# Three-layer SAGE graph convolution with a top-2 mixture-of-experts block, written with explicit semaphores: table preparation, gather ring, one-hot segment sums, dense stages

A Trainium2 kernel in raw Bass, reviewed for correctness before it was run.

## The reference

~~~python
import numpy as np
import jax
import jax.numpy as jnp
def _softmax(x, axis=-1):
    return jax.nn.softmax(x, axis=axis)
def _gelu(x):
    return jax.nn.gelu(x, approximate=True)
def _silu(x):
    return jax.nn.silu(x)
def _sigmoid(x):
    return jax.nn.sigmoid(x)
def _layernorm(x, axis=-1, eps=1e-05):
    m = jnp.mean(x, axis=axis, keepdims=True)
    v = jnp.var(x, axis=axis, keepdims=True)
    return (x - m) / jnp.sqrt(v + eps)
def _scatter_add(tgt, idx, src, axis=0):
    return tgt.at[idx].add(src)
def _segment_sum(src, seg, n):
    return jax.ops.segment_sum(src, seg, n)
kernel_name = 'mk_gnn_ffn_d1_gnn_r8_2d5070'
def setup_inputs(seed: int=0):
    np.random.seed(seed)
    _w = jnp.asarray
    def _rec_inputs():
        import jax
        import jax.numpy as jnp
        _gk = jax.random.key(seed)
        x = -0.0003713 + 1 * jax.random.normal(jax.random.fold_in(_gk, 1), (12500, 256), jnp.float32)
        _s = jax.random.randint(jax.random.fold_in(_gk, 2), (100000,), 0, 12500, jnp.int32)
        _d = jax.random.randint(jax.random.fold_in(_gk, 3), (100000,), 0, 12500, jnp.int32)
        _loop = jnp.arange(12500, dtype=jnp.int32)
        src = jnp.concatenate([_s, _d, _loop])
        dst = jnp.concatenate([_d, _s, _loop])
        _o = jnp.argsort(dst, stable=True)
        src = src[_o]
        dst = dst[_o]
        return (x, src, dst)
    x, src, dst = _rec_inputs()
    def _L0_gnn_setup():
        import jax, jax.numpy as jnp
        import numpy as np
        N_NODES = 6250
        N_EDGES = 100000
        D_IN = 256
        D_HID = 256
        D_OUT = 256
        def _sage_conv(x, src, dst, Wl, bl, Wr, num_nodes):
            msg = x[src]
            agg = jax.ops.segment_sum(msg, dst, num_segments=num_nodes)
            deg = jax.ops.segment_sum(jnp.ones((src.shape[0],), x.dtype), dst, num_segments=num_nodes)
            mean = agg / jnp.maximum(deg, 1.0)[:, None]
            return jnp.einsum('nd,od->no', mean, Wl) + bl + jnp.einsum('nd,od->no', x, Wr)
        key = jax.random.key(seed)
        ks = jax.random.split(key, 12)
        x = jax.random.normal(ks[0], (N_NODES, D_IN), dtype=jnp.float32)
        edge_index = jax.random.randint(ks[1], (2, N_EDGES), 0, N_NODES, dtype=jnp.int32)
        def lin(k, dout, din):
            return jax.random.normal(k, (dout, din), dtype=jnp.float32) * (1.0 / np.sqrt(din))
        return {'x': x, 'edge_index': edge_index, 'W1l': lin(ks[2], D_HID, D_IN), 'b1l': jnp.zeros((D_HID,), jnp.float32), 'W1r': lin(ks[3], D_HID, D_IN), 'W2l': lin(ks[4], D_HID, D_HID), 'b2l': jnp.zeros((D_HID,), jnp.float32), 'W2r': lin(ks[5], D_HID, D_HID), 'W3l': lin(ks[6], D_OUT, D_HID), 'b3l': jnp.zeros((D_OUT,), jnp.float32), 'W3r': lin(ks[7], D_OUT, D_HID)}
    _L0_gnn_all = _L0_gnn_setup()
    _L0_gnn_in = {k: v for k, v in _L0_gnn_all.items() if k in ('W1l', 'b1l', 'W1r', 'W2l', 'b2l', 'W2r', 'W3l', 'b3l', 'W3r')}
    del _L0_gnn_all
    def _L0_ffn_setup():
        import jax, jax.numpy as jnp
        import numpy as np
        E, D, H, TOP_K = (6, 256, 256, 2)
        ROUTER_H = D // 2
        key = jax.random.key(seed)
        ks = jax.random.split(key, 12)
        s = 1.0 / np.sqrt(D)
        sh = 1.0 / np.sqrt(H)
        sr = 1.0 / np.sqrt(ROUTER_H)
        return {'features': jax.random.normal(ks[0], (8, 512, D), dtype=jnp.float32), 'router_w1': jax.random.uniform(ks[1], (D, ROUTER_H), jnp.float32, -s, s), 'router_b1': jnp.zeros((ROUTER_H,), jnp.float32), 'router_w2': jax.random.uniform(ks[2], (ROUTER_H, E), jnp.float32, -sr, sr), 'router_b2': jnp.zeros((E,), jnp.float32), 'expert_w1': jax.random.uniform(ks[3], (E, D, H), jnp.float32, -s, s), 'expert_b1': jnp.zeros((E, H), jnp.float32), 'expert_w2': jax.random.uniform(ks[4], (E, H, H), jnp.float32, -sh, sh), 'expert_b2': jnp.zeros((E, H), jnp.float32), 'expert_w3': jax.random.uniform(ks[5], (E, H, D), jnp.float32, -sh, sh), 'expert_b3': jnp.zeros((E, D), jnp.float32)}
    _L0_ffn_all = _L0_ffn_setup()
    _L0_ffn_in = {k: v for k, v in _L0_ffn_all.items() if k in ('router_w1', 'router_b1', 'router_w2', 'router_b2', 'expert_w1', 'expert_b1', 'expert_w2', 'expert_b2', 'expert_w3', 'expert_b3')}
    del _L0_ffn_all
    return {'x': x, 'src': src, 'dst': dst, 'L0_gnn_W1l': _L0_gnn_in['W1l'], 'L0_gnn_b1l': _L0_gnn_in['b1l'], 'L0_gnn_W1r': _L0_gnn_in['W1r'], 'L0_gnn_W2l': _L0_gnn_in['W2l'], 'L0_gnn_b2l': _L0_gnn_in['b2l'], 'L0_gnn_W2r': _L0_gnn_in['W2r'], 'L0_gnn_W3l': _L0_gnn_in['W3l'], 'L0_gnn_b3l': _L0_gnn_in['b3l'], 'L0_gnn_W3r': _L0_gnn_in['W3r'], 'L0_ffn_router_w1': _L0_ffn_in['router_w1'], 'L0_ffn_router_b1': _L0_ffn_in['router_b1'], 'L0_ffn_router_w2': _L0_ffn_in['router_w2'], 'L0_ffn_router_b2': _L0_ffn_in['router_b2'], 'L0_ffn_expert_w1': _L0_ffn_in['expert_w1'], 'L0_ffn_expert_b1': _L0_ffn_in['expert_b1'], 'L0_ffn_expert_w2': _L0_ffn_in['expert_w2'], 'L0_ffn_expert_b2': _L0_ffn_in['expert_b2'], 'L0_ffn_expert_w3': _L0_ffn_in['expert_w3'], 'L0_ffn_expert_b3': _L0_ffn_in['expert_b3']}
def reference(x, src, dst, L0_gnn_W1l, L0_gnn_b1l, L0_gnn_W1r, L0_gnn_W2l, L0_gnn_b2l, L0_gnn_W2r, L0_gnn_W3l, L0_gnn_b3l, L0_gnn_W3r, L0_ffn_router_w1, L0_ffn_router_b1, L0_ffn_router_w2, L0_ffn_router_b2, L0_ffn_expert_w1, L0_ffn_expert_b1, L0_ffn_expert_w2, L0_ffn_expert_b2, L0_ffn_expert_w3, L0_ffn_expert_b3):
    import jax
    import jax.numpy as jnp
    def _L0_gnn_ref(x, edge_index, W1l, b1l, W1r, W2l, b2l, W2r, W3l, b3l, W3r):
        import jax, jax.numpy as jnp
        import numpy as np
        N_NODES = 6250
        N_EDGES = 100000
        D_IN = 256
        D_HID = 256
        D_OUT = 256
        def _sage_conv(x, src, dst, Wl, bl, Wr, num_nodes):
            msg = x[src]
            agg = jax.ops.segment_sum(msg, dst, num_segments=num_nodes)
            deg = jax.ops.segment_sum(jnp.ones((src.shape[0],), x.dtype), dst, num_segments=num_nodes)
            mean = agg / jnp.maximum(deg, 1.0)[:, None]
            return jnp.einsum('nd,od->no', mean, Wl) + bl + jnp.einsum('nd,od->no', x, Wr)
        src, dst = (edge_index[0], edge_index[1])
        n = x.shape[0]
        h = _sage_conv(x, src, dst, W1l, b1l, W1r, n)
        h = jax.nn.relu(h)
        h = _sage_conv(h, src, dst, W2l, b2l, W2r, n)
        h = jax.nn.relu(h)
        h = _sage_conv(h, src, dst, W3l, b3l, W3r, n)
        return h
    def _L0_ffn_ref(features, router_w1, router_b1, router_w2, router_b2, expert_w1, expert_b1, expert_w2, expert_b2, expert_w3, expert_b3):
        import jax, jax.numpy as jnp
        import numpy as np
        E, D, H, TOP_K = (6, 256, 256, 2)
        ROUTER_H = D // 2
        rh = jax.nn.relu(features @ router_w1 + router_b1)
        expert_logits = jax.nn.softmax(rh @ router_w2 + router_b2, axis=-1)
        top_w, top_i = jax.lax.top_k(expert_logits, TOP_K)
        routing_weights = jax.nn.softmax(top_w, axis=-1)
        h1 = jax.nn.relu(jnp.einsum('bsd,edh->bseh', features, expert_w1) + expert_b1)
        h2 = jax.nn.relu(jnp.einsum('bseh,ehf->bsef', h1, expert_w2) + expert_b2)
        expert_out = jnp.einsum('bsef,efo->bseo', h2, expert_w3) + expert_b3
        sel = jnp.take_along_axis(expert_out, top_i[:, :, :, None], axis=2)
        combined = jnp.sum(sel * routing_weights[..., None], axis=2)
        return combined
    edge_index = jnp.stack([src, dst])
    x = x + _L0_gnn_ref(_layernorm(x, axis=-1), edge_index, L0_gnn_W1l, L0_gnn_b1l, L0_gnn_W1r, L0_gnn_W2l, L0_gnn_b2l, L0_gnn_W2r, L0_gnn_W3l, L0_gnn_b3l, L0_gnn_W3r)
    x = x + _L0_ffn_ref(_layernorm(x, axis=-1)[None], L0_ffn_router_w1, L0_ffn_router_b1, L0_ffn_router_w2, L0_ffn_router_b2, L0_ffn_expert_w1, L0_ffn_expert_b1, L0_ffn_expert_w2, L0_ffn_expert_b2, L0_ffn_expert_w3, L0_ffn_expert_b3)[0]
    return x
_drawn_inputs = setup_inputs
def setup_inputs(seed=0):
    import zlib
    import numpy as np
    out = dict(_drawn_inputs(seed))
    spreads = {'L0_gnn_b1l': (0.0, 0.1),
     'L0_gnn_b2l': (0.0, 0.1),
     'L0_gnn_b3l': (0.0, 0.1),
     'L0_ffn_router_b1': (0.0, 0.1),
     'L0_ffn_router_b2': (0.0, 0.1),
     'L0_ffn_expert_b1': (0.0, 0.8),
     'L0_ffn_expert_b2': (0.0, 0.358),
     'L0_ffn_expert_b3': (0.0, 0.1)}
    factors = {}
    for name, (base, spread) in spreads.items():
        noise = np.random.default_rng([zlib.crc32(name.encode()), seed]).standard_normal(out[name].shape)
        drawn = base * np.exp(spread * noise) if base else spread * noise
        out[name] = jnp.asarray(drawn.astype(out[name].dtype))
    for name, factor in factors.items():
        out[name] = (out[name] * factor).astype(out[name].dtype)
    return out
~~~

## The kernel

A first version; none has passed the check yet.

The kernel projects node features first (`x@Wl` as messages, `x@Wr+b` as a rest term). It then sums messages over destination-sorted edges by multiplying gathered rows with one-hot matrices and adding each product into an SBUF accumulator whose extra column counts the degree. A schedule of 1764 (edge tile, node tile) steps is computed on the chip from each edge tile's first destination. The rows arrive through an 18-slot ring of indirect DMAs. The last layer fuses residual, layer norm, router, top-2 gates and six experts per pair of node tiles.

~~~python
from contextlib import ExitStack
import concourse.bass as bass
from concourse import mybir
F32 = mybir.dt.float32
I32 = mybir.dt.int32
U32 = mybir.dt.uint32
I16 = mybir.dt.int16
ALU = mybir.AluOpType
ACT = mybir.ActivationFunctionType
AX = mybir.AxisListType
P = 128
N = 12500
E = 212500
D = 256
DC = D // P
NT = -(-N // P)
NP = NT // 2
ET = -(-E // P)
STEPS = 36
STEPS_ALL = NP * STEPS
KB = -(-STEPS_ALL // P)
KPAD = KB * P
EB = -(-ET // P)
EPAD = EB * P
LAYERS = 3
ROW = D + 1
RING = 18
THIRD = 12
CLAIM = 3
HOTS = 6
AHEAD = 4
BANKS = 3
NE = 6
FAR = 14000
FIRST_SLOT = 8
assert NT == 2 * NP and STEPS_ALL >= ET + NT - 1
assert STEPS % RING == STEPS % HOTS == STEPS % BANKS == STEPS % THIRD == 0
assert FAR - P * (STEPS_ALL + AHEAD - ET) >= P and FAR < 2 ** 15 and FAR >= P * NT
PV_DIAG = 3
PV_ROWS = PV_DIAG + EB + -(-EB // 4) + KB + 2
PV_PLACE = PV_ROWS + 2
PV_ALL = PV_PLACE + 3 * KB
V_INPUT, V_MEAN, V_LAST = 3, 3, 21
HOTS_ALL = STEPS_ALL + AHEAD
def build(nc, x, edges, tile_first, wconv, bconv, rw1, rb1, rw2, rb2, w1, b1, w2, b2, w3, b3, out):
    msgs = [nc.dram_tensor(f"messages_{j}", (NT * P, D), F32, kind="Internal").ap() for j in range(2)]
    rest = nc.dram_tensor("rest", (NT * P, D), F32, kind="Internal").ap()
    step_tile_dram = nc.dram_tensor("step_tile_dram", (1, KPAD), I16, kind="Internal").ap()
    def rows(a):
        return a.rearrange("(t p) d -> p t d", p=P)
    with ExitStack() as ctx:
        def sb(name, shape, dt=F32):
            return ctx.enter_context(nc.sbuf_tensor(name, shape, dt))
        def ps(name, shape):
            return ctx.enter_context(nc.psum_tensor(name, shape, F32))
        def sem(name):
            return ctx.enter_context(nc.semaphore(name))
        sums = sb("sums", [P, NT * ROW])
        ring = sb("ring", [P, RING, ROW])
        hot = sb("hot", [P, HOTS, P])
        index_tab = sb("index_tab", [P, KPAD], I16)
        local_tab = sb("local_tab", [P, KPAD], I16)
        place = sb("place", [1, KPAD], I16)
        index = sb("index", [P, STEPS], I32)
        ident = sb("ident", [P, P])
        iota_col = sb("iota_col", [P, P])
        ones = sb("ones", [P, P])
        eps = sb("eps", [P, 1])
        wc = sb("wc", [P, LAYERS, DC, 2 * D])
        bc = sb("bc", [P, LAYERS, D])
        w1s = sb("w1s", [P, NE, DC, D])
        w2s = sb("w2s", [P, NE, DC, D])
        w3s = sb("w3s", [P, NE, DC, D])
        b1s = sb("b1s", [P, NE, DC])
        b2s = sb("b2s", [P, NE, DC])
        b3s = sb("b3s", [NE, D])
        rw1s = sb("rw1s", [P, DC, P])
        rb1s = sb("rb1s", [P, 1])
        rw2s = sb("rw2s", [P, NE])
        rb2s = sb("rb2s", [P, NE])
        stats = sb("stats", [P, 2, 6])
        mv = sb("mv", [P, 2, 2])
        std = sb("std", [P, 2])
        rstd = sb("rstd", [P, 2])
        inv = sb("inv", [P, 2])
        u = sb("u", [P, 2, D])
        hT = sb("hT", [P, DC, 2 * P])
        msg_out = sb("msg_out", [P, 2, D])
        rest_out = sb("rest_out", [P, 2, D])
        rest_in = sb("rest_in", [P, 2, D])
        x_in = rest_out
        y = msg_out
        rh = sb("rh", [P, 2 * P])
        h1 = wc[:, 1, :, :].rearrange("p a (b n) -> p a b n", b=DC)
        h2 = wc[:, 2, :, :].rearrange("p a (b n) -> p a b n", b=DC)
        sm = sb("sm", [P, 2, 8])
        prob = sb("prob", [P, 2, 8])
        top = sb("top", [P, 2, 8])
        top_at = sb("top_at", [P, 2, 8], U32)
        at = sb("at", [P, 2, 8])
        col = sb("col", [P, 8, 2])
        pick = sb("pick", [P, 2, 2, NE])
        gate = sb("gate", [P, 2, NE])
        gateT = sb("gateT", [NE, 2 * P])
        part = [ps(f"part{b}", [P, 512]) for b in range(BANKS)]
        turn = ps("turn", [P, 2, DC, P])
        wide = [ps(f"wide{b}", [P, 512]) for b in range(2)]
        narrow = [ps(f"narrow{b}", [P, 2, D]) for b in range(2)]
        const_in = sem("const_in")
        x_loaded = sem("x_loaded")
        weights_in = sem("weights_in")
        first_in = sem("first_in")
        tab_rows_in = sem("tab_rows_in")
        place_out = sem("place_out")
        place_in = sem("place_in")
        msg_stored = [sem(f"msg_stored{t}") for t in range(2)]
        rest_stored = [sem(f"rest_stored{t}") for t in range(2)]
        rest_loaded = [sem(f"rest_loaded{t}") for t in range(2)]
        xin_loaded = [sem(f"xin_loaded{t}") for t in range(2)]
        out_stored = [sem(f"out_stored{t}") for t in range(2)]
        gathered = [sem(f"gathered{r}") for r in range(RING)]
        consts_made = sem("consts_made")
        prep_v = sem("prep_v")
        prep_t = sem("prep_t")
        vseq = sem("vseq")
        index_staged = sem("index_staged")
        hot_made = sem("hot_made")
        step_done = sem("step_done")
        added = sem("added")
        ve_passed = sem("ve_passed")
        gp_passed = sem("gp_passed")
        u_made = [sem(f"u_made{t}") for t in range(2)]
        turned = sem("turned")
        hT_made = [sem(f"hT_made{t}") for t in range(2)]
        multiplied = [sem(f"multiplied{t}") for t in range(2)]
        msg_made = [sem(f"msg_made{t}") for t in range(2)]
        rest_made = [sem(f"rest_made{t}") for t in range(2)]
        rest_used = [sem(f"rest_used{t}") for t in range(2)]
        var_made = sem("var_made")
        std_made = sem("std_made")
        router = sem("router")
        rh_made = sem("rh_made")
        shifted = sem("shifted")
        exped = sem("exped")
        gate_made = sem("gate_made")
        gateT_made = sem("gateT_made")
        unit_done = sem("unit_done")
        hid_made = [sem(f"hid_made{b}") for b in range(2)]
        mixed = sem("mixed")
        U_L1, U_L2, U_OUT = 0, 1, 2
        UNITS = [(U_L1, 0), (U_L1, 1), (U_L2, 0), (U_L1, 2), (U_L2, 1), (U_OUT, 0), (U_L1, 3), (U_L2, 2), (U_OUT, 1),
                 (U_L1, 4), (U_L2, 3), (U_OUT, 2), (U_L1, 5), (U_L2, 4), (U_OUT, 3), (U_L2, 5), (U_OUT, 4), (U_OUT, 5)]
        HIDDEN = [n for n in UNITS if n[0] != U_OUT]
        NU, NH = len(UNITS), len(HIDDEN)
        ef = sb("ef", [P, EB])
        ei = sb("ei", [P, EB], I32)
        ecount = sb("ecount", [P, KB])
        kvec = sb("kvec", [P, KB])
        kd = sb("kd", [P, KB])
        kd128 = sb("kd128", [P, KB])
        erow = sb("erow", [P, KB], I32)
        placei = sb("placei", [P, KB], I16)
        base_all = ring[:, :, :].rearrange("p a b -> p (a b)")[:, 0:EPAD]
        count_scr = ring[:, :, :].rearrange("p a b -> p (a b)")[:, EPAD:2 * EPAD]
        tab_rows = sb("tab_rows", [P, 2, 2 * P], I32)
        base_banks = part + wide[0:1]
        tab_f = rest_in
        def load_weights(sp):
            for c in range(DC):
                sp.dma_start(wc[:, :, c, :], wconv[:, c * P:(c + 1) * P, :].rearrange("l p n -> p l n")).then_inc(weights_in, 16)
        block = ctx.enter_context(nc.Block())
        def layer_base(layer):
            return layer * STEPS_ALL
        @block.sync
        def _(sp):
            sp.dma_start(ei[:, :], tile_first).then_inc(first_in, 16)
            load_weights(sp)
            sp.dma_start(bc[:, :, :], bconv.rearrange("(a l) d -> a l d", a=1).to_broadcast([P, LAYERS, D])).then_inc(weights_in, 16)
            CH = NT // 7
            for c in range(7):
                sp.dma_start(sums[:, :].rearrange("p (t w) -> p t w", w=ROW)[:, c * CH:(c + 1) * CH, 0:D],
                             rows(x)[:, c * CH:(c + 1) * CH, :]).then_inc(x_loaded, 16)
            for s, d in ((w1s, w1), (w2s, w2), (w3s, w3)):
                for c in range(DC):
                    sp.dma_start(s[:, :, c, :], d[:, c * P:(c + 1) * P, :].rearrange("e p n -> p e n")).then_inc(const_in, 16)
            sp.dma_start(rw1s[:, :, :], rw1.rearrange("(c p) n -> p c n", p=P)).then_inc(const_in, 16)
            sp.dma_start(rw2s[:, :], rw2).then_inc(const_in, 16)
            sp.dma_start(b3s[:, :], b3).then_inc(const_in, 16)
            sp.dma_start(rb2s[:, :], rb2.rearrange("(a d) -> a d", a=1).to_broadcast([P, NE])).then_inc(const_in, 16)
            sp.dma_start(rb1s[:, :], rb1.rearrange("(d a) -> d a", a=1)).then_inc(const_in, 16)
            sp.dma_start(b1s[:, :, :], b1).then_inc(const_in, 16)
            sp.dma_start(b2s[:, :, :], b2).then_inc(const_in, 16)
            sp.wait_ge(prep_v, PV_PLACE)
            with nc.allow_non_contiguous_dma(reason="KPAD elements, once"):
                sp.dma_start(step_tile_dram.rearrange("a (m p) -> p (a m)", p=P), placei[:, :]).then_inc(place_out, 16)
            sp.wait_ge(place_out, 16)
            sp.dma_start(place[:, :], step_tile_dram).then_inc(place_in, 16)
            def store_products(stage, q, t):
                for made, buf, stored, to in ((msg_made, msg_out, msg_stored, msgs[stage % 2]), (rest_made, rest_out, rest_stored, rest)):
                    sp.wait_ge(made[t], stage * NP + q + 1)
                    sp.dma_start(rows(to)[:, bass.ds(2 * q + t, 1), :], buf[:, t:t + 1, :]).then_inc(stored[t], 16)
            def load_rest(layer, q, t):
                sp.wait_ge(rest_used[t], layer * NP + q)
                sp.dma_start(rest_in[:, t:t + 1, :], rows(rest)[:, bass.ds(2 * q + t, 1), :]).then_inc(rest_loaded[t], 16)
                if layer == LAYERS - 1:
                    sp.dma_start(x_in[:, t:t + 1, :], rows(x)[:, bass.ds(2 * q + t, 1), :]).then_inc(xin_loaded[t], 16)
            def store_out(q, t):
                sp.wait_ge(mixed, q * (NE + 1) + NE + 1)
                sp.dma_start(rows(out)[:, bass.ds(2 * q + t, 1), :], y[:, t:t + 1, :]).then_inc(out_stored[t], 16)
            with sp.Fori(0, NP) as q:
                for t in range(2):
                    store_products(0, q, t)
            for layer in range(LAYERS):
                for t in range(2):
                    sp.wait_ge(rest_stored[t], 16 * NP * (layer + 1))
                with sp.Fori(0, NP) as q:
                    for t in range(2):
                        load_rest(layer, q, t)
                    for t in range(2):
                        if layer < LAYERS - 1:
                            store_products(layer + 1, q, t)
                        else:
                            store_out(q, t)
            for t in range(2):
                sp.wait_ge(msg_stored[t], 16 * NP * LAYERS)
                sp.wait_ge(out_stored[t], 16 * NP)
        @block.gpsimd
        def _(gp):
            gp.iota(iota_col[:, :], [[1, P]], base=0, channel_multiplier=0, allow_small_or_imprecise_dtypes=True).then_inc(consts_made, 1)
            gp.iota(ident[:, :], [[1, P]], base=0, channel_multiplier=-1, allow_small_or_imprecise_dtypes=True).then_inc(consts_made, 1)
            gp.iota(ef[:, :], [[P, EB]], base=0, channel_multiplier=1, allow_small_or_imprecise_dtypes=True).then_inc(consts_made, 1)
            gp.iota(kvec[:, :], [[P, KB]], base=0, channel_multiplier=1, allow_small_or_imprecise_dtypes=True).then_inc(consts_made, 1)
            gp.memset(ones[:, :], 1.0).then_inc(consts_made, 1)
            gp.memset(eps[:, :], 1e-5).then_inc(consts_made, 1)
            gp.memset(prob[:, :, :], -1.0).then_inc(consts_made, 1)
            gp.wait_ge(prep_v, PV_ROWS)
            for m in range(KB):
                if m >= 2:
                    gp.wait_ge(prep_v, PV_PLACE + 3 * (m - 1))
                gp.indirect_dma_start(tab_rows[:, m % 2, :], None, edges, bass.IndirectOffsetOnAxis(ap=erow[:, m:m + 1], axis=0)).then_inc(tab_rows_in, 16)
                gp.wait_ge(tab_rows_in, 16 * (m + 1))
            gp.memset(ring[:, :, D:ROW], 1.0).then_inc(consts_made, 1)
            def gather(layer, i, n):
                if n % THIRD == 0:
                    gp.wait_ge(index_staged, layer * NP * 3 + i * 3 + n // THIRD + 1)
                if n % CLAIM == 0:
                    gp.wait_ge(step_done, layer_base(layer) + i * STEPS + n + CLAIM)
                    gp.sem_inc(gp_passed, 1)
                gp.indirect_dma_start(ring[:, n % RING, 0:D], None, msgs[layer % 2],
                                      bass.IndirectOffsetOnAxis(ap=index[:, n:n + 1], axis=0)).then_inc(gathered[n % RING], 16)
            for layer in range(LAYERS):
                for t in range(2):
                    gp.wait_ge(msg_stored[t], 16 * NP * (layer + 1))
                with gp.Fori(0, NP) as i:
                    for n in range(STEPS):
                        gather(layer, i, n)
        @block.tensor
        def _(te):
            te.sem_inc(step_done, RING)
            for b in range(EB):
                te.wait_ge(prep_v, PV_DIAG + b + 1)
                te.matmul(base_banks[b // 4][:, (b % 4) * P:(b % 4 + 1) * P], ones[:, :], u[:, b % 4 // 2, (b % 2) * P:(b % 2 + 1) * P],
                          start=True, stop=True).then_inc(prep_t, 1)
            for m in range(KB):
                for j in range(2):
                    te.wait_ge(prep_v, PV_PLACE + 3 * m + 1)
                    te.transpose(narrow[m % 2][:, j, 0:P], tab_f[:, j, (m % 2) * P:(m % 2 + 1) * P], ident[:, :]).then_inc(prep_t, 1)
            def step(layer, i, n):
                k = layer_base(layer) + i * STEPS + n
                te.wait_ge(gathered[n % RING], 16 * (layer * NP * (STEPS // RING) + i * (STEPS // RING) + n // RING + 1))
                te.wait_ge(hot_made, layer * HOTS_ALL + i * STEPS + n + 1)
                te.wait_ge(added, k + 1)
                te.matmul(part[n % BANKS][:, 0:ROW], hot[:, n % HOTS, :], ring[:, n % RING, :], start=True, stop=True).then_inc(step_done, 1)
            def turn_pair(stage, q):
                for t in range(2):
                    te.wait_ge(hT_made[t], stage * NP + q)
                for t in range(2):
                    te.wait_ge(u_made[t], stage * NP + q + 1)
                    for c in range(DC):
                        mm = te.transpose(turn[:, t, c, :], u[:, t, c * P:(c + 1) * P], ident[:, :])
                mm.then_inc(turned, 1)
            def products(stage, q, t):
                te.wait_ge(hT_made[t], stage * NP + q + 1)
                te.wait_ge(msg_made[t], stage * NP + q)
                te.wait_ge(rest_made[t], stage * NP + q)
                for c in range(DC):
                    mm = te.matmul(wide[t][:, :], hT[:, c, t * P:(t + 1) * P], wc[:, stage, c, :], start=(c == 0), stop=(c == DC - 1))
                mm.then_inc(multiplied[t], 1)
            def route_hidden(q):
                for t in range(2):
                    te.wait_ge(hT_made[t], LAYERS * NP + q + 1)
                te.wait_ge(mixed, q * (NE + 1))
                for c in range(DC):
                    mm = te.matmul(narrow[0][:, 0, :], rw1s[:, c, :], hT[:, c, :], start=(c == 0), stop=(c == DC - 1))
                mm.then_inc(router, 1)
            def route_logits(q):
                te.wait_ge(rh_made, q + 1)
                for t in range(2):
                    mm = te.matmul(narrow[1][:, t, 0:NE], rh[:, t * P:(t + 1) * P], rw2s[:, :], start=True, stop=True)
                mm.then_inc(router, 1)
            def turn_gates(q):
                te.wait_ge(gate_made, q + 1)
                for t in range(2):
                    mm = te.transpose(narrow[0][0:NE, 0, t * P:(t + 1) * P], gate[:, t, :], ident[:, :])
                mm.then_inc(router, 1)
            def mix_bias(q):
                te.wait_ge(gateT_made, q + 1)
                for t in range(2):
                    mm = te.matmul(narrow[1][:, t, :], gateT[:, t * P:(t + 1) * P], b3s[:, :], start=True, stop=True)
                mm.then_inc(router, 1)
            def unit(q, j):
                kind, e = UNITS[j]
                if kind == U_OUT:
                    a = HIDDEN.index((U_L2, e))
                    te.wait_ge(hid_made[a % 2], q * (NH // 2) + a // 2 + 1)
                    if e >= 1:
                        te.wait_ge(mixed, q * (NE + 1) + e)
                    for t in range(2):
                        for c in range(DC):
                            mm = te.matmul(narrow[e % 2][:, t, :], h2[:, e % 2, c, t * P:(t + 1) * P], w3s[:, e, c, :],
                                           start=(c == 0), stop=(c == DC - 1))
                else:
                    a = HIDDEN.index((kind, e))
                    te.wait_ge(hid_made[a % 2], q * (NH // 2) + a // 2)
                    if kind == U_L2:
                        s = HIDDEN.index((U_L1, e))
                        te.wait_ge(hid_made[s % 2], q * (NH // 2) + s // 2 + 1)
                    w = w1s if kind == U_L1 else w2s
                    for o in range(DC):
                        for c in range(DC):
                            rhs = hT[:, c, :] if kind == U_L1 else h1[:, e % 2, c, :]
                            mm = te.matmul(wide[a % 2][:, o * D:(o + 1) * D], w[:, e, c, o * P:(o + 1) * P], rhs,
                                           start=(c == 0), stop=(c == DC - 1))
                mm.then_inc(unit_done, 1)
            te.wait_ge(prep_v, PV_ALL)
            te.wait_ge(weights_in, 16 * (DC + 1))
            te.wait_ge(consts_made, 8)
            turn_pair(0, 0)
            with te.Fori(0, NP - 1) as q:
                turn_pair(0, q + 1)
                for t in range(2):
                    products(0, q, t)
            for t in range(2):
                products(0, NP - 1, t)
            for layer in range(LAYERS):
                with te.Fori(0, NP) as i:
                    for n in range(STEPS):
                        step(layer, i, n)
                if layer == LAYERS - 1:
                    te.wait_ge(const_in, 16 * 13)
                    for t in range(2):
                        te.wait_ge(msg_made[t], LAYERS * NP)
                        te.wait_ge(rest_made[t], LAYERS * NP)
                with te.Fori(0, NP) as q:
                    turn_pair(layer + 1, q)
                    if layer < LAYERS - 1:
                        for t in range(2):
                            products(layer + 1, q, t)
                    else:
                        route_hidden(q)
                        route_logits(q)
                        for j in range(5):
                            unit(q, j)
                        turn_gates(q)
                        mix_bias(q)
                        for j in range(5, NU):
                            unit(q, j)
        @block.scalar
        def _(ac):
            def stage_index(layer, i, third):
                s = slice(third * THIRD, (third + 1) * THIRD)
                if i is None:
                    ac.wait_ge(step_done, layer_base(layer) + RING)
                    ac.copy(index[:, s], index_tab[:, s]).then_inc(index_staged, 1)
                else:
                    ac.wait_ge(step_done, RING + layer_base(layer) + i * STEPS + (third + 1) * THIRD)
                    ac.copy(index[:, s], index_tab[:, bass.ds((i + 1) * STEPS + third * THIRD, THIRD)]).then_inc(index_staged, 1)
            def turn_out(stage, q, t):
                ac.wait_ge(turned, stage * NP + q + 1)
                if stage < LAYERS:
                    ac.wait_ge(multiplied[t], stage * NP + q)
                else:
                    ac.wait_ge(unit_done, q * NU)
                func = ACT.Relu if 0 < stage < LAYERS else ACT.Copy
                ac.activation(hT[:, :, t * P:(t + 1) * P], turn[:, t, :, :], func).then_inc(hT_made[t], 1)
            def messages_out(stage, q, t):
                ac.wait_ge(multiplied[t], stage * NP + q + 1)
                ac.wait_ge(rest_made[t], stage * NP + q + 1)
                ac.wait_ge(msg_stored[t], 16 * (stage * NP + q))
                ac.activation(msg_out[:, t, :], wide[t][:, 0:D], ACT.Copy).then_inc(msg_made[t], 1)
            def deviations(n):
                ac.wait_ge(var_made, n + 1)
                ac.activation(std[:, :], mv[:, :, 1], ACT.Sqrt, bias=eps[:, 0:1]).then_inc(std_made, 1)
            def router_hidden(q):
                ac.wait_ge(router, 4 * q + 1)
                ac.activation(rh[:, :], narrow[0][:, 0, :], ACT.Relu, bias=rb1s[:, 0:1]).then_inc(rh_made, 1)
            def exp_probs(q):
                ac.wait_ge(shifted, 2 * q + 1)
                ac.activation(prob[:, :, 0:NE], sm[:, :, 0:NE], ACT.Exp).then_inc(exped, 1)
            def exp_gates(q):
                ac.wait_ge(shifted, 2 * q + 2)
                ac.activation(col[:, 3, :], col[:, 2, :], ACT.Exp).then_inc(exped, 1)
            def gates_out(q):
                ac.wait_ge(router, 4 * q + 3)
                ac.activation(gateT[:, :], narrow[0][0:NE, 0, :], ACT.Copy).then_inc(gateT_made, 1)
            def hidden_out(q, a):
                kind, e = HIDDEN[a]
                ac.wait_ge(unit_done, q * NU + UNITS.index((kind, e)) + 1)
                to, bias = (h1, b1s) if kind == U_L1 else (h2, b2s)
                for o in range(DC):
                    op = ac.activation(to[:, e % 2, o, :], wide[a % 2][:, o * D:(o + 1) * D], ACT.Relu, bias=bias[:, e, o:o + 1])
                op.then_inc(hid_made[a % 2], 1)
            ac.wait_ge(consts_made, 7)
            deviations(0)
            for t in range(2):
                turn_out(0, 0, t)
            with ac.Fori(0, NP - 1) as q:
                deviations(q + 1)
                for t in range(2):
                    turn_out(0, q + 1, t)
                    messages_out(0, q, t)
            for t in range(2):
                messages_out(0, NP - 1, t)
            ac.wait_ge(prep_v, PV_ALL)
            for layer in range(LAYERS):
                for third in range(3):
                    stage_index(layer, None, third)
                with ac.Fori(0, NP - 1) as i:
                    for third in range(3):
                        stage_index(layer, i, third)
                if layer == LAYERS - 1:
                    ac.wait_ge(const_in, 16 * 13)
                with ac.Fori(0, NP) as q:
                    if layer == LAYERS - 1:
                        deviations(q + NP)
                    for t in range(2):
                        turn_out(layer + 1, q, t)
                    if layer < LAYERS - 1:
                        for t in range(2):
                            messages_out(layer + 1, q, t)
                    else:
                        router_hidden(q)
                        exp_probs(q)
                        exp_gates(q)
                        for a in range(5):
                            hidden_out(q, a)
                        gates_out(q)
                        for a in range(5, NH):
                            hidden_out(q, a)
        @block.vector
        def _(ve):
            count = [0]
            def prep(ins):
                ins.then_inc(prep_v, 1)
                count[0] += 1
                return count[0]
            def settle():
                ve.wait_ge(prep_v, count[0])
            ve.sem_inc(added, BANKS)
            ve.wait_ge(consts_made, 7)
            prep(ve.tensor_scalar(ident[:, :], ident[:, :], 0.0, None, ALU.is_equal))
            ve.wait_ge(first_in, 16)
            prep(ve.tensor_scalar(ei[:, :], ei[:, :], 7, None, ALU.arith_shift_right))
            settle()
            prep(ve.tensor_tensor(ef[:, :], ef[:, :], ei[:, :], ALU.add))
            settle()
            assert count[0] == PV_DIAG
            for b in range(EB):
                if b >= 4:
                    ve.wait_ge(prep_t, b - 3)
                prep(ve.tensor_scalar(u[:, b % 4 // 2, (b % 2) * P:(b % 2 + 1) * P], ident[:, :], ef[:, b:b + 1], None, ALU.mult))
            ve.wait_ge(prep_t, EB)
            for g in range(-(-EB // 4)):
                w = min(4, EB - 4 * g) * P
                prep(ve.tensor_copy(base_all[:, g * 512:g * 512 + w], base_banks[g][:, 0:w]))
            settle()
            for m in range(KB):
                prep(ve.tensor_scalar(count_scr[:, 1:ET], base_all[:, 1:ET], kvec[:, m:m + 1], None, ALU.is_le, ALU.add, accum_out=ecount[:, m:m + 1]))
                settle()
            prep(ve.tensor_tensor(kd[:, :], kvec[:, :], ecount[:, :], ALU.subtract))
            prep(ve.tensor_copy(erow[:, :], ecount[:, :]))
            assert count[0] == PV_ROWS, count
            settle()
            prep(ve.tensor_scalar(kd128[:, :], kd[:, :], float(P), None, ALU.mult))
            prep(ve.tensor_scalar(placei[:, :], kd[:, :], float(NT - 1), float(ROW), ALU.min, ALU.mult))
            assert count[0] == PV_PLACE, count
            settle()
            for m in range(KB):
                assert count[0] == PV_PLACE + 3 * m
                ve.wait_ge(tab_rows_in, 16 * (m + 1))
                if m >= 2:
                    ve.wait_ge(prep_t, EB + 2 * (m - 1))
                h = slice((m % 2) * P, (m % 2 + 1) * P)
                ve.tensor_copy(tab_f[:, 0, h], tab_rows[:, m % 2, 0:P])
                prep(ve.tensor_scalar(tab_f[:, 1, h], tab_rows[:, m % 2, P:2 * P], kd128[:, m:m + 1], None, ALU.subtract))
                ve.wait_ge(prep_t, EB + 2 * (m + 1))
                prep(ve.tensor_copy(index_tab[:, m * P:(m + 1) * P], narrow[m % 2][:, 0, 0:P]))
                prep(ve.tensor_copy(local_tab[:, m * P:(m + 1) * P], narrow[m % 2][:, 1, 0:P]))
            settle()
            assert count[0] == PV_ALL, count
            def clear(q, t):
                return ve.tensor_scalar(sums[:, bass.ds((2 * q + t) * ROW, ROW)], ones[:, 0:1].to_broadcast([P, ROW]), 0.0, None, ALU.mult)
            def wait_apart():
                ve.sem_inc(ve_passed, 1)
            def chain(base):
                n = [0]
                def done(op):
                    op.then_inc(vseq, 1)
                    n[0] += 1
                def settled():
                    ve.wait_ge(vseq, base + n[0])
                return done, settled, n
            def pair_norm(done, settled, srcs, n):
                for t in range(2):
                    done(ve.bn_stats(stats[:, t, :], srcs[t]))
                settled()
                wait_apart()
                for t in range(2):
                    op = ve.bn_aggr(mv[:, t, :], stats[:, t, :])
                op.then_inc(var_made, 1)
                ve.wait_ge(std_made, n + 1)
                done(ve.reciprocal(rstd[:, :], std[:, :]))
                settled()
            def normalise(stage, q, srcs, t):
                ve.wait_ge(turned, stage * NP + q)
                ve.tensor_scalar(u[:, t, :], srcs[t], mv[:, t, 0:1], rstd[:, t:t + 1], ALU.subtract, ALU.mult).then_inc(u_made[t], 1)
            def rest_rows(stage, q, t):
                ve.wait_ge(multiplied[t], stage * NP + q + 1)
                ve.wait_ge(rest_stored[t], 16 * (stage * NP + q))
                ve.tensor_tensor(rest_out[:, t, :], wide[t][:, D:2 * D], bc[:, stage, :], ALU.add).then_inc(rest_made[t], 1)
            def make_hot(layer, at_step, n):
                ve.tensor_scalar(hot[:, n % HOTS, :], iota_col[:, :], local_tab[:, at_step], None, ALU.is_equal).then_inc(hot_made, 1)
            def add(layer, i, n, where):
                k = layer_base(layer) + i * STEPS + n
                ve.wait_ge(step_done, RING + k + 1)
                ve.wait_ge(added, BANKS + k)
                to = sums[:, bass.ds(where, ROW)]
                ve.tensor_tensor(to, to, part[n % BANKS][:, 0:ROW], ALU.add).then_inc(added, 1)
            def places(i, third):
                return nc.values_load_multi_w_load_instructions(
                    place[0:1, bass.ds(i * STEPS + third * THIRD, THIRD)], engines=[mybir.EngineType.DVE], min_val=0, max_val=(NT - 1) * ROW,
                    skip_runtime_bounds_check_because="the table is clamped to the last node tile")[1]
            def mean_scale(done, settled, q):
                for t in range(2):
                    done(ve.tensor_scalar(inv[:, t:t + 1], sums[:, bass.ds((2 * q + t) * ROW + D, 1)], 1.0, None, ALU.max))
                settled()
                done(ve.reciprocal(rstd[:, :], inv[:, :]))
                settled()
            def mean_plus_rest(layer, q, t, to):
                ve.wait_ge(rest_loaded[t], 16 * (layer * NP + q + 1))
                return ve.scalar_tensor_tensor(to, sums[:, bass.ds((2 * q + t) * ROW, D)], rstd[:, t:t + 1], rest_in[:, t, :], ALU.mult, ALU.add)
            def mean(layer, q):
                done, settled, n = chain(V_INPUT * NP + layer * NP * V_MEAN + q * V_MEAN)
                mean_scale(done, settled, q)
                for t in range(2):
                    ve.wait_ge(turned, (layer + 1) * NP + q)
                    mean_plus_rest(layer, q, t, u[:, t, :]).then_inc(u_made[t], 1)
                for t in range(2):
                    ve.wait_ge(u_made[t], (layer + 1) * NP + q + 1)
                    clear(q, t).then_inc(rest_used[t], 1)
                assert n[0] == V_MEAN
            def last_chain(q):
                return chain(V_INPUT * NP + (LAYERS - 1) * NP * V_MEAN + q * V_LAST)
            def final_rows(c, q):
                done, settled, n = c
                mean_scale(done, settled, q)
                for t in range(2):
                    ve.wait_ge(out_stored[t], 16 * q)
                    done(mean_plus_rest(LAYERS - 1, q, t, y[:, t, :]))
                settled()
                for t in range(2):
                    ve.wait_ge(xin_loaded[t], 16 * (q + 1))
                    ve.tensor_tensor(y[:, t, :], y[:, t, :], x_in[:, t, :], ALU.add).then_inc(rest_used[t], 1)
                for t in range(2):
                    ve.wait_ge(rest_used[t], (LAYERS - 1) * NP + q + 1)
                srcs = [y[:, t, :] for t in range(2)]
                pair_norm(done, settled, srcs, NP + q)
                for t in range(2):
                    normalise(LAYERS, q, srcs, t)
            def route(c, q):
                done, settled, n = c
                def spread(a):
                    return a.unsqueeze(2).to_broadcast([P, 2, NE])
                ve.wait_ge(router, 4 * q + 2)
                done(ve.tensor_tensor(sm[:, :, 0:NE], narrow[1][:, :, 0:NE], rb2s[:, :].unsqueeze(1).to_broadcast([P, 2, NE]), ALU.add))
                settled()
                done(ve.tensor_reduce(col[:, 0, :], sm[:, :, 0:NE], AX.X, ALU.max))
                settled()
                ve.tensor_tensor(sm[:, :, 0:NE], sm[:, :, 0:NE], spread(col[:, 0, :]), ALU.subtract).then_inc(shifted, 1)
                ve.wait_ge(exped, 2 * q + 1)
                done(ve.tensor_reduce(col[:, 1, :], prob[:, :, 0:NE], AX.X, ALU.add))
                settled()
                done(ve.reciprocal(col[:, 4, :], col[:, 1, :]))
                settled()
                done(ve.tensor_tensor(prob[:, :, 0:NE], prob[:, :, 0:NE], spread(col[:, 4, :]), ALU.mult))
                settled()
                wait_apart()
                for t in range(2):
                    done(ve.max(top[:, t, :], prob[:, t, :]))
                settled()
                ve.tensor_tensor(col[:, 2, :], top[:, :, 1], top[:, :, 0], ALU.subtract).then_inc(shifted, 1)
                for t in range(2):
                    op = ve.max_index(top_at[:, t, :], top[:, t, :], prob[:, t, :])
                done(op)
                settled()
                done(ve.tensor_copy(at[:, :, :], top_at[:, :, :]))
                ve.wait_ge(exped, 2 * q + 2)
                done(ve.tensor_scalar(col[:, 5, :], col[:, 3, :], 1.0, None, ALU.add))
                settled()
                done(ve.reciprocal(col[:, 6, :], col[:, 5, :]))
                settled()
                done(ve.tensor_tensor(col[:, 7, :], col[:, 3, :], col[:, 6, :], ALU.mult))
                settled()
                for t in range(2):
                    for r in range(2):
                        op = ve.tensor_scalar(pick[:, t, r, :], iota_col[:, 0:NE], at[:, t, r:r + 1], col[:, 6 + r, t:t + 1], ALU.is_equal, ALU.mult)
                done(op)
                settled()
                ve.tensor_tensor(gate[:, :, :], pick[:, :, 0, :], pick[:, :, 1, :], ALU.add).then_inc(gate_made, 1)
                assert n[0] == V_LAST, n
            def mix_bias_in(q):
                ve.wait_ge(router, 4 * q + 4)
                ve.tensor_tensor(y[:, :, :], y[:, :, :], narrow[1][:, :, :], ALU.add).then_inc(mixed, 1)
            def mix_expert(q, e):
                ve.wait_ge(unit_done, q * NU + UNITS.index((U_OUT, e)) + 1)
                ve.wait_ge(mixed, q * (NE + 1) + e + 1)
                for t in range(2):
                    op = ve.scalar_tensor_tensor(y[:, t, :], narrow[e % 2][:, t, :], gate[:, t, e:e + 1], y[:, t, :], ALU.mult, ALU.add)
                op.then_inc(mixed, 1)
            ve.wait_ge(x_loaded, 16 * 7)
            ve.wait_ge(weights_in, 16 * (DC + 1))
            def input_rows(q):
                done, settled, n = chain(q * V_INPUT)
                srcs = [sums[:, bass.ds((2 * q + t) * ROW, D)] for t in range(2)]
                pair_norm(done, settled, srcs, q)
                assert n[0] == V_INPUT
                for t in range(2):
                    normalise(0, q, srcs, t)
                for t in range(2):
                    ve.wait_ge(u_made[t], q + 1)
                    clear(q, t)
            input_rows(0)
            with ve.Fori(0, NP - 1) as q:
                input_rows(q + 1)
                for t in range(2):
                    rest_rows(0, q, t)
            for t in range(2):
                rest_rows(0, NP - 1, t)
            ve.wait_ge(place_in, 16)
            for layer in range(LAYERS):
                for n in range(AHEAD):
                    ve.wait_ge(step_done, RING + layer_base(layer))
                    make_hot(layer, slice(n, n + 1), n)
                with ve.Fori(0, NP) as i:
                    for n in range(STEPS):
                        if n % THIRD == 0:
                            where = places(i, n // THIRD)
                        make_hot(layer, bass.ds(i * STEPS + n + AHEAD, 1), n + AHEAD)
                        add(layer, i, n, where[n % THIRD])
                ve.wait_ge(added, BANKS + layer_base(layer + 1))
                if layer == LAYERS - 1:
                    ve.wait_ge(const_in, 16 * 13)
                with ve.Fori(0, NP) as q:
                    if layer < LAYERS - 1:
                        mean(layer, q)
                        for t in range(2):
                            rest_rows(layer + 1, q, t)
                    else:
                        c = last_chain(q)
                        final_rows(c, q)
                        route(c, q)
                        mix_bias_in(q)
                        for e in range(NE):
                            mix_expert(q, e)
_INS = ["x", "edges", "tile_first", "wconv", "bconv", "rw1", "rb1", "rw2", "rb2", "w1", "b1", "w2", "b2", "w3", "b3"]
def kernel(**inputs):
    import numpy as np
    import concourse.bacc as bacc
    from concourse.bass_utils import run_bass_kernel_spmd
    a = {k: np.asarray(v) for k, v in inputs.items()}
    more = EPAD * P - E
    src = np.concatenate([a["src"], np.zeros(more, a["src"].dtype)]).reshape(EPAD, P)
    dst = np.concatenate([a["dst"], np.full(more, FAR, a["dst"].dtype)]).reshape(EPAD, P)
    laid = {
        "x": np.concatenate([a["x"], np.zeros((NT * P - N, D), a["x"].dtype)]),
        "edges": np.concatenate([src, dst], axis=1),
        "tile_first": dst[:, 0].reshape(EB, P).T,
        "wconv": np.stack([np.concatenate([a[f"L0_gnn_W{n}l"].T, a[f"L0_gnn_W{n}r"].T], axis=1) for n in (1, 2, 3)]),
        "bconv": np.stack([a[f"L0_gnn_b{n}l"] for n in (1, 2, 3)]),
        "b1": a["L0_ffn_expert_b1"].reshape(NE, DC, P).transpose(2, 0, 1),
        "b2": a["L0_ffn_expert_b2"].reshape(NE, DC, P).transpose(2, 0, 1),
        "w1": a["L0_ffn_expert_w1"], "w2": a["L0_ffn_expert_w2"], "w3": a["L0_ffn_expert_w3"], "b3": a["L0_ffn_expert_b3"],
        "rw1": a["L0_ffn_router_w1"], "rb1": a["L0_ffn_router_b1"], "rw2": a["L0_ffn_router_w2"], "rb2": a["L0_ffn_router_b2"],
    }
    nc = bacc.Bacc("TRN2", target_bir_lowering=False, num_devices=1)
    arrays, args = {}, []
    for name in _INS:
        arrays[f"in_{name}"] = v = np.ascontiguousarray(laid[name])
        args.append(nc.dram_tensor(f"in_{name}", v.shape, mybir.dt.from_np(v.dtype), kind="ExternalInput").ap())
    args.append(nc.dram_tensor("result", (NT * P, D), F32, kind="ExternalOutput").ap())
    build(nc, *args)
    r = run_bass_kernel_spmd(nc, [arrays], core_ids=[0])
    return r.results[0]["result"][:N]
~~~

## The check

The check is the build for the chip, then a run in the instruction-level simulator with its race detector on. The run must end, and the outputs must be finite and agree with the reference within bounds. The ways it can end:

A. it passes
B. a data race: two accesses to the same memory (SBUF, PSUM or DRAM) that nothing orders, a PSUM bank conflict among them
C. a semaphore race: a wait that different increments can meet, or an increment or clear that is not ordered with a wait and can change what the wait sees
D. deadlock or hang: instructions wait on each other for ever, whether the build finds the cycle, the simulator stops, or the run times out
E. NaN or inf turns up in an output or on the way
F. wrong values: finite, but they differ from the reference by more than the check allows
G. a read of memory that was never written or still holds another tile's data, or an access out of bounds
H. the build refuses the kernel: no space, an operand or instruction that the hardware rules do not allow, or a check of the builder such as low-precision accumulation
I. the chip stops the program with an error

## The review, before the run

**Sizes.** NT=98, NP=49, ET=1661, STEPS_ALL=1764, KB=14 and EB=13. The SBUF tensors add up to about 204.5 KB per partition, and the Trainium skill's SBUF page leaves 208 KiB usable. PSUM is 3 `part` + 1 `turn` + 2 `wide` + 2 `narrow` = 8 banks exactly. About 70 semaphores are used.

**Schedule.** Edge tile e starts at step e+base(e). `ecount` counts such starts up to k, and the node tile is `kd = k - ecount`. 1758 steps are needed and 1764 exist. Padding destinations give 14000-128*107 = 304 at the furthest hot, so they never match. `placei` peaks at 97*257 = 24929 and fits int16. Hots read `local_tab` up to column 1767 of 1792.

**Preparation.** `prep_v` counts 3+13+4+14+2 = 36, then 38, then 80, which matches the constants. The four diagonal slots in `u` wait on `prep_t >= b-3`. `tab_rows` reuse waits on `PV_PLACE + 3*(m-1)`. `base_all` and `count_scr` live in `ring`, and their last use precedes PV_ROWS. The ring memset and the gathers come later than that.

**Gather ring.** Slot k%18 needs step k-18, that is `step_done >= k+1`. The claim of three waits for k+3, with 18 preloaded. `gathered` has one DMA in flight per slot. `index` thirds are rewritten only after the steps that used them. `index_staged` gives 3+48*3 = 147 per layer, as gpsimd expects.

**Hot and part.** `make_hot` for k+4 overwrites the slot of step k-2, and `add(k-1)` has already waited for step k-1. `hot_made` is 1768 per layer, equal to HOTS_ALL. Step k needs `added >= k+1`, so add k-3 is done and the bank is free. Each add waits for the previous one, so the read-modify-write on `sums` is ordered. A `clear` reaches the next adds through `hot_made`, the matmul and `step_done`.

**Dense stages.** `wide[t]` is read by vector, then by scalar after `rest_made`. The next product waits for both `msg_made` and `rest_made`, so no bank is shared. `turn` waits for both halves of `hT_made`. The single `rest` DRAM buffer is safe because a row's store follows `rest_rows`, which follows `rest_loaded`.

**Last layer aliases.**
- `y` is `msg_out`. Vector reaches it only after the gathers, which waited for every message store.
- `x_in` is `rest_out`. SP waited for all rest stores first.
- `h1` and `h2` lie in `wc` stages 1 and 2, whose products are finished.
- The reuse of `h1[e%2]` and `h2[e%2]` is covered by unit order. For example, (L2,2) is unit 7 and OUT 0 is unit 5.
- `narrow[e%2]` waits for `mixed >= 7q+e`. `mixed` counts 7 per pair and `vseq` counts 21.

**Same-engine reads after writes.** Each has a `settled()` or a round trip. Where only the last of two operations increments, the code relies on in-order completion.

**Initialisation.** `prob` columns 6 and 7 hold -1, ring column 256 holds 1, and the degree column is cleared before the first add. Padding rows stay finite through eps and the `max` with 1.

**Deadlock.** In stage 0, `turn_pair(q+1)` needs `hT_made` of q and `u_made` of q+1, and `products(q)` then releases scalar. In the router, scalar's two exponentials depend only on vector and on matmuls already issued. No cycle was found.

**Numerics.** Everything is fp32. Integers passing through the PE stay far below 2^24. The gates equal the softmax over two probabilities.

**Least trusted.** The operand forms carry the most doubt. `places` loads registers from an int16 `place` at a dynamic offset. `make_hot` uses an int16 pointer scalar at a register address. `final_rows` puts `bn_stats` directly behind register-valued waits, while `bn_aggr` and `max` get `wait_apart()`. The Trainium skill's VectorE page allows [P,1] scalars of any 1-, 2- or 4-byte dtype, which supports the second. Nothing shown contradicts the other two.

Chances: A 54%, B 11%, C 4%, D 7%, E 1%, F 6%, G 3%, H 13%, I 1%.

Forecast: A

## The result

The version passed the check.

## Why

The run shows only that the whole version passes. No earlier try and no run with a part left out is shown, so the reasons below come from reading the code. Every broken variant named here was not run.

**Ring.** Before gathers k, k+1 and k+2, gpsimd executes `gp.wait_ge(step_done, layer_base(layer) + i * STEPS + n + CLAIM)`. With 18 preloaded, the value k+3 means steps up to k-16 have finished. Step k-16 is the last user of the slot that gather k+2 fills. Without `+ CLAIM`, the three gathers could write slots that steps k-18 to k-16 still read.

The same wait keeps one DMA in flight per `gathered[n % RING]`, because step k-18 has already waited for its own full count.

**PSUM in the step loop.** Matmul k waits `te.wait_ge(added, k + 1)`. With 3 preloaded, adds up to k-3 are done, and add k-3 was the reader of `part[k % 3]`. Waiting for k instead would let the matmul write the bank during that read.

**Accumulator.** Consecutive steps often hit the same node tile. `ve.wait_ge(added, BANKS + k)` makes add k wait for add k-1, so the read of `sums` is never stale.

**One-hot tiles.** `make_hot` for k+4 reuses the slot of step k-2. In program order it follows `add` k-1, which waited for step k-1. HOTS leaves one slot of slack.

**Shared product bank.** Vector reads columns 256 to 511 of `wide[t]` and scalar reads columns 0 to 255 of the same bank. `ac.wait_ge(rest_made[t], stage * NP + q + 1)` puts scalar's read after vector's. Without that line the two reads are unordered on one bank, and the check counts a bank conflict as a race.

**Gate order.** TensorE's code order in the last layer is units 0 to 4, `turn_gates`, `mix_bias`, then unit 5 onward. Scalar runs `hidden_out` 0 to 4, then `gates_out`, then the rest. Units 0 to 4 are exactly HIDDEN entries 0 to 4, so `gates_out` waits only for work that TensorE can issue without a later scalar instruction.

Suppose scalar did six hidden blocks first. In code order `mix_bias` stands before unit 6 on TensorE, and `hidden_out(q, 5)` stands before `gates_out` on scalar. Scalar would wait for unit 6 while TensorE waited for `gateT_made`, for ever.

**Single `rest` buffer.** Pair q's row is overwritten after `rest_made`. That follows `ve.wait_ge(rest_loaded[t], 16 * (layer * NP + q + 1))` in vector's order, so the old row has been read.

**Unwritten bytes.** The x load fills columns 0 to 255 of each `sums` row and leaves the degree column unwritten. `clear` multiplies `ones` by 0.0 rather than scaling `sums` in place, so it reads none of the unwritten bytes. It covers all 257 columns.

**Totals.** `const_in` receives 6+7 = 13 DMAs and is awaited at `16 * 13`. `weights_in` receives 3 and is awaited at `16 * (DC + 1)`. `x_loaded` receives 7. Each is awaited only at its full total, so DMAs that finish out of order cannot satisfy a wait early.

**Schedule.** At most 1661+97 = 1758 steps are needed of 1764. The spare steps repeat the last edge tile with node tiles 98 to 103: its 20 real destinations get negative local indices and its `FAR` destinations stay above 127, so they add zero rows.

The evidence does not settle how close the result comes to the bounds. Nor does it show how near any second and third router probabilities lie. It also does not show whether `wait_apart()` is needed, since no run leaves it out.

## On a chip

The Trainium skill's page "ScalarE: Activation LUTs" says that `exp` and `sqrt` are table fits and not fp32-exact, so on a chip a near tie between the second and third expert could pick another expert than the reference does. How the simulator evaluates these functions, and how fp32 matmul rounding on the chip compares with it, is not shown.

## The review in hindsight

The forecast A was right. What decided it was putting numbers on each reuse distance: step k-18 for the ring slot, step k-2 for the hot slot, add k-3 for the `part` bank. The per-layer totals 147 and 1768 and the `prep_v` counts 36/38/80 were matched against the waits or constants as well. The alias checks on `y`, `x_in`, `h1` and `h2` were needed too, since each rests on a chain through several engines.

The three places called least trusted were `places`, the int16 pointer scalar in `make_hot`, and `bn_stats` behind register-valued waits. All of them went through the build and the run.

Two checks are missing. The review counts one DMA in flight per `gathered` slot, but never counts `const_in`, `weights_in` and `x_loaded`, where many DMAs share one semaphore. They are safe only because each wait asks for the full total. The line "Everything is fp32" also passes over the discrete choice in the router: `max` and `max_index` can turn a tiny difference into another expert. Both are gaps in the argument, not errors in the outcome.

## What to carry to other kernels

For a hand-synchronised ring, write down for each wait which earlier step its value proves finished, preload included, and compare that with the last user of the slot. Where several DMAs share a semaphore, check either that only one is in flight or that the wait asks for the full total. Where two engines read different columns of one PSUM bank, look for the wait that keeps the reads apart. In an interleaved pipeline, list each engine's code order and check that every wait points to work that can be issued before it.
